# A change to a kernel

A Trainium2 kernel in raw Bass. Each change is traced through the code before it is run; then its result is given, and at the end why.

## The inputs

From the reference program:

~~~python
kernel_name = 'mk_cond_seq_d2_seqx_r8_66cf1c'
~~~

The reference program's inputs, by name, type and shape:

~~~text
x: float32 [32, 128, 128]
cond_256: float32 [32, 32]
fside_BxS_0: float32 [32, 128]
L0_cond_norm_w: float32 [128, 32]
L0_cond_up_w: float32 [1024, 128]
L0_cond_down_w: float32 [128, 512]
L1_cond_W_t1: float32 [128, 32]
L1_cond_b_t1: float32 [128]
L1_cond_W_t2: float32 [128, 128]
L1_cond_b_t2: float32 [128]
L1_cond_W_c: float32 [768, 128]
L1_cond_b_c: float32 [768]
L1_cond_W_qkv: float32 [384, 128]
L1_cond_b_qkv: float32 [384]
L1_cond_W_o: float32 [128, 128]
L1_cond_b_o: float32 [128]
L1_cond_W_f1: float32 [512, 128]
L1_cond_b_f1: float32 [512]
L1_cond_W_f2: float32 [128, 512]
L1_cond_b_f2: float32 [128]
~~~

## The kernel

This version passes the check below. Parts that the changes do not touch are left out, as marked.

~~~python
from contextlib import ExitStack
import numpy as np
import concourse.bass as bass
from concourse import mybir
F32 = mybir.dt.float32
BF16 = mybir.dt.bfloat16
ALU = mybir.AluOpType
ACT = mybir.ActivationFunctionType
X_AXIS = mybir.AxisListType.X
P = 128
B = 32
D = 128
C = 32
FF = 512
FC = FF // P
NH = 16
DH = D // NH
GRP = 4
GT = GRP * P
NG = B // GRP
NQ = 4
HQ = NH // NQ
VW = 32
Q_PART = [0, 0, 0, 1, 1, 2]
K_PART = [0, 1, 2, 0, 1, 0]
K_MAX = DH * len(Q_PART)
K_EXP = K_MAX + 3
BF16_ONES = float(np.array([0x3F803F80], np.uint32).view(np.float32)[0])
ROUND = 1.5 * 2.0 ** 23
EARLY = dict(up=2 * FF, down=FF, eye=P, scale_fside=B, b_t1=1, b_t2=1, t2=D)
LATE = dict(cw=6 * D, b_c=6, wq=D, wk=D, wv=D, wo=D, f1=FF, f2=FF, b_q=1, b_k=1, b_v=1, b_o=1,
            b_f1=FC, b_f2=1)
def columns(widths):
    at, out = 0, {}
    for name, w in widths.items():
        out[name] = (at, at + w)
        at += w
    return out, at
EARLY_AT, EARLY_W = columns(EARLY)
LATE_AT, LATE_W = columns(LATE)
class Count:
    def __init__(self, eng, i, width):
        self.eng, self.i, self.width, self.kept = eng, i, width, {}
        self.static = isinstance(i, int)
    def at(self, c, times=1, plus=0, now=False):
        by, add = self.width * times, c * times + plus
        if self.static:
            return by * self.i + add
        if (by, add) not in self.kept:
            self.kept[by, add] = self.eng.snap(self.i * by + add)
            if now:
                self.eng.to_reg(self.kept[by, add])
        return self.kept[by, add]
    def per(self, width):
        other = Count(self.eng, self.i, width)
        other.kept = self.kept
        return other
    def live(self, c, total):
        return not self.static or 0 <= self.width * self.i + c < total
def passes(eng, width, first, last, total, body):
    for i in range(first):
        body(Count(eng, i, width))
    with eng.Fori(first, last) as i:
        body(Count(eng, i, width))
    for i in range(last, total):
        body(Count(eng, i, width))
def build(nc, x, early, late, cond, out):
    x_d = x.rearrange("b t d -> t b d")
    out_d = out.rearrange("b t d -> t b d")
    with ExitStack() as ctx:
        def sb(name, shape, dt=F32):
            return ctx.enter_context(nc.sbuf_tensor(name, shape, dt))
        def sem(name):
            return ctx.enter_context(nc.semaphore(name))
        def sems(name, n):
            return [sem(f"{name}{k}") for k in range(n)]
# ... lines 77 to 80 left out
        def we(name):
            a, b = EARLY_AT[name]
            return w_early[:, a:b]
        def wl(name):
            a, b = LATE_AT[name]
            return w_late[:, a:b]
        eye = we("eye")
# ... lines 88 to 117 left out
        stats = sb("stats", [P, GRP, 6])
        mv = sb("mv", [P, GRP, 2])
        var_e = sb("var_e", [P, GRP])
        rstd = sb("rstd", [P, GRP])
        xc = sb("xc", [P, GRP, D])
        xn = sb("xn", [P, GRP, D])
        h1T = sb("h1T", [D, GRP, P])
        q_f = sb("q_f", [D, GT])
        k_f = sb("k_f", [D, GT])
        q_rest = sb("q_rest", [D, GT])
        k_rest = sb("k_rest", [D, GT])
        q_part = sb("q_part", [D, 3, GT], BF16)
        k_part = sb("k_part", [D, 3, GT], BF16)
        q_st = [sb(f"q_st{n}", [64, NH, GT], BF16) for n in range(2)]
        k_st = [sb(f"k_st{n}", [64, NH, GT], BF16) for n in range(2)]
        v_aug = sb("v_aug", [P, 2, GRP, NH, VW])
        mx = sb("mx", [P, 2, NH])
        m_rest = sb("m_rest", [P, NH])
# ... lines 136 to 139 left out
        o_inv = sb("o_inv", [P, NQ, HQ])
        o_tok = sb("o_tok", [P, NQ, HQ, DH])
        oT = sb("oT", [D, B * P])
        projT = sb("projT", [D, GRP, P])
# ... lines 144 to 146 left out
        psum = ctx.enter_context(nc.psum_tensor("psum", [P, 8, 512], F32))
        def bank(n):
            return psum[:, n, :]
        x_loaded, early_loaded, late_loaded, cond_loaded = sem("x_loaded"), sem("early_loaded"), sem("late_loaded"), sem("cond_loaded")
        const_set, half_set, eye_b_set, kv_const_set = sem("const_set"), sem("half_set"), sem("eye_b_set"), sem("kv_const_set")
        scale0_mm, scale0_set, t1_mm, t1_set, t2_mm, t2_set, c_set, mods_mm, mods_set = (
            sem(n) for n in ("scale0_mm", "scale0_set", "t1_mm", "t1_set", "t2_mm", "t2_set", "c_set", "mods_mm", "mods_set"))
        wabs_set, wabs_mm, wstep_set, winv_set, wrnd_set, wint_set, wtern_set, wternT_mm, wternT_set = (
            sem(n) for n in ("wabs_set", "wabs_mm", "wstep_set", "winv_set", "wrnd_set", "wint_set", "wtern_set", "wternT_mm", "wternT_set"))
        ssq_act, ssq_dve, ms_set, rstd0_set = sem("ssq_act"), sem("ssq_dve"), sem("ms_set"), sem("rstd0_set")
        a_xn, a_xT, a_h0T, a_gate_mm, a_val_mm, a_gate, a_hid, a_amax, a_qstep, a_qscale, a_ystep, a_hrnd, a_hint, a_hintT_mm, a_hintT, a_y_mm, a_x1 = (
            sem("a_" + n) for n in ("xn", "xT", "h0T", "gate_mm", "val_mm", "gate", "hid", "amax", "qstep", "qscale", "ystep", "hrnd", "hint", "hintT_mm", "hintT", "y_mm", "x1"))
        g_stats, g_mv, g_var, g_rstd, g_xc, g_xn, g_xT, g_h1T, g_q_mm, g_k_mm, g_v_mm, g_q, g_k, g_v, g_split = (
            sem("g_" + n) for n in ("stats", "mv", "var", "rstd", "xc", "xn", "xT", "h1T", "q_mm", "k_mm", "v_mm", "q", "k", "v", "split"))
        g_q_split, g_k_split, q_stacked, k_stacked = sem("g_q_split"), sem("g_k_split"), sem("q_stacked"), sem("k_stacked")
        b_s, b_max, b_s2, b_exp, b_av = (sems("b_" + n, NQ) for n in ("s", "max", "s2", "exp", "av"))
        b_m1, b_mrest, b_m2, b_m, b_mT_mm, b_mT, m_stacked, b_oraw, b_o4, b_oinv, b_otok, b_oT_mm, b_oT = (
            sem("b_" + n) for n in ("m1", "mrest", "m2", "m", "mT_mm", "mT", "m_stacked", "oraw", "o4", "oinv", "otok", "oT_mm", "oT"))
        c_proj_mm, c_proj, c_res_mm, c_x2, c_stats, c_mv, c_var, c_rstd, c_xc, c_xn, c_xT, c_h2T, c_f2_mm, c_yT, c_y_mm, c_out, stored = (
            sem("c_" + n) for n in ("proj_mm", "proj", "res_mm", "x2", "stats", "mv", "var", "rstd", "xc", "xn", "xT", "h2T", "f2_mm", "yT", "y_mm", "out", "stored"))
        c_f1_mm, c_gelu = sems("c_f1_mm", FC), sems("c_gelu", FC)
        block = ctx.enter_context(nc.Block())
        def mm(o, w, m, start=True, stop=True):
            return nc.tensor.matmul(o, w, m, start=start, stop=stop)
        def tile_cols(t, off, n=1):
            return t[:, off:off + n * D] if isinstance(off, int) else t[:, bass.ds(off, n * D)]
        def col(t, c):
            return t[:, c:c + 1] if isinstance(c, int) else t[:, bass.ds(c, 1)]
        @block.sync
        def _(sp):
            sp.dma_start(w_cond[:, :], cond).then_inc(cond_loaded, 16)
            for g in range(0, NG, 2):
                sp.dma_start(x_tok[:, g * GT:(g + 2) * GT], x_d[:, g * GRP:(g + 2) * GRP, :]).then_inc(x_loaded, 16)
            sp.dma_start(w_late[:, :], late).then_inc(late_loaded, 16)
            def stack_q(g, rows):
                for r in rows:
                    sp.dma_start(q_st[g % 2][DH * r:DH * r + DH, :, :], q_part[:, Q_PART[r], :]).then_inc(q_stacked, 16)
            def stack_k(g, rows):
                for r in rows:
                    sp.dma_start(k_st[g % 2][DH * r:DH * r + DH, :, :], k_part[:, K_PART[r], :]).then_inc(k_stacked, 16)
            def attention(t):
                two = t.per(2)
                for j in range(8):
                    b = j - 8
                    g = (j + 1) // 4 - 1
                    stacks = two.live(g, NG)
                    def send_max():
                        if t.live(b + 1, B):
                            n = (b + 1) % 8
                            transposed = t.at(b + 2, now=True)
                            sp.wait_ge(b_mT, transposed)
                            sp.dma_start(q_st[n // 4][K_MAX:K_EXP, :, (n % 4) * P:(n % 4 + 1) * P],
                                         m_T[:, n % 2, :]).then_inc(m_stacked, 16)
                    if j % 4 == 3:
                        send_max()
                        if stacks:
                            ready, exps_done = two.at(g + 1, now=True), t.at(b + 1, now=True)
                            sp.wait_ge(g_q, ready)
                            if two.live(g - 2, NG):
                                sp.wait_ge(b_s2[3], exps_done)
                            stack_q(g, [0, 1, 2])
                    elif j % 4 == 0:
                        if stacks:
                            ready = two.at(g + 1, now=True)
                            sp.wait_ge(g_q_split, ready)
                            stack_q(g, [3])
                        send_max()
                        if stacks:
                            stack_q(g, [4, 5])
                            sp.wait_ge(g_k, ready)
                            stack_k(g, [0, 3, 5])
                    elif j % 4 == 1:
                        if stacks:
                            ready = two.at(g + 1, now=True)
                            sp.wait_ge(g_k_split, ready)
                            stack_k(g, [1])
                        send_max()
                        if stacks:
                            stack_k(g, [4, 2])
                    else:
                        send_max()
            sp.wait_ge(kv_const_set, 4)
            passes(sp, 8, 2, 4, 5, attention)
            def store(t):
                if t.live(-3, NG):
                    g = t.at(-3, GRP, now=True)
                    sp.wait_ge(c_out, t.at(-2))
                    dst = out_d[:, g:g + GRP, :] if t.static else out_d[:, bass.ds(g, GRP), :]
                    sp.dma_start(dst, out_t[:, :, :]).then_inc(stored, 16)
            passes(sp, 1, 4, 8, NG + 3, store)
            sp.wait_ge(stored, 16 * NG)
        @block.tensor
        def _(pe):
            pe.wait_ge(cond_loaded, 16)
# ... lines 241 to 260 left out
            def gated_mlp(t):
                for j in range(4):
# ... lines 263 to 268 left out
                    if t.live(j, B):
                        pe.wait_ge(a_xn, t.at(j + 1))
                        if t.live(j - 1, B):
                            pe.wait_ge(a_h0T, t.at(j))
                        nc.tensor.transpose(bank(0)[:, 0:P], xn0[:, j % 2, :], eye).then_inc(a_xT, 1)
                    if t.live(j - 3, B):
                        n = (j - 3) % 2
# ... lines 276 to 297 left out
            def scores(c, q, sem_, k_rows, base):
                qs, ks, t0 = q_st[c // 4], k_st[c // 4], (c % 4) * P
                for h in range(HQ):
                    qh, kh = qs[0:k_rows, q * HQ + h, t0:t0 + P], ks[0:k_rows, q * HQ + h, t0:t0 + P]
                    w, m = (qh, kh) if k_rows == K_MAX else (kh, qh)
                    last = mm(bank(base + q % 2)[:, h * P:(h + 1) * P], w, m)
                last.then_inc(sem_, 1)
            def attention(t):
                two = t.per(2)
                for j in range(8):
                    b, pb = j - 8, j - 6
                    on, pre = t.live(b, B), t.live(pb, B)
                    g = j // 4
                    def exp_pass(q):
                        if not on:
                            return
                        if q == 0:
                            pe.wait_ge(m_stacked, t.at(b + 1, 16))
                        if q >= 2:
                            pe.wait_ge(b_exp[q - 2], t.at(b + 1))
                        if q == 1 and t.live(b - 2, B):
                            pe.wait_ge(b_oT, t.at(b - 1))
                        scores(b % 8, q, b_s2[q], K_EXP, 2)
                    def max_pass(q):
                        if not pre:
                            return
                        if q == 0 and j % 4 == 2:
                            pe.wait_ge(q_stacked, two.at(g, 16 * len(Q_PART)))
                            pe.wait_ge(k_stacked, two.at(g, 16 * len(K_PART)))
                        if q >= 2:
                            pe.wait_ge(b_max[q - 2], t.at(pb + 1))
                        elif t.live(pb - 1, B):
                            pe.wait_ge(b_max[q + 2], t.at(pb))
                        scores(pb % 8, q, b_s[q], K_MAX, 0)
                    def weigh(q):
                        if not on:
                            return
                        pe.wait_ge(b_exp[q], t.at(b + 1))
                        if q == 0 and j % 4 == 0:
                            pe.wait_ge(g_v, two.at(g - 1))
                        for r in range(HQ):
                            last = mm(bank(4)[VW * r:VW * (r + 1), q * P:(q + 1) * P],
                                      v_aug[:, g % 2, b % 4, q * HQ + r, :], probs[:, q, r, :])
                        last.then_inc(b_av[q], 1)
                    def to_tokens(c):
                        pe.wait_ge(b_oraw, t.at(c + 1))
                        for s in range(NQ):
                            last = nc.tensor.transpose(bank(5)[:, s * P:(s + 1) * P], o_raw[:, s, :], eye)
                        last.then_inc(b_o4, 1)
                    def to_features(c):
                        pe.wait_ge(b_otok, t.at(c + 1))
                        nc.tensor.transpose(bank(7)[:, 0:P], o_tok[:, :, :, :].rearrange("p a b c -> p (a b c)"), eye).then_inc(b_oT_mm, 1)
                    exp_pass(0)
                    exp_pass(1)
                    max_pass(0)
                    if t.live(b + 1, B):
                        pe.wait_ge(b_m, t.at(b + 2))
                    max_pass(1)
                    if t.live(b + 1, B):
                        nc.tensor.transpose(bank(7).bitcast(BF16)[0:3 * NH, 0:P],
                                            m_part[:, (b + 1) % 2, :, :].rearrange("p a h -> p (a h)"),
                                            eye_b[:, :]).then_inc(b_mT_mm, 1)
                    if t.live(b - 1, B):
                        to_tokens(b - 1)
                    exp_pass(2)
                    if j % 4 == 2 and two.live(g, NG):
                        pe.wait_ge(g_h1T, two.at(g + 1))
                        mm(bank(6), wl("wq"), h1T[:, :, :]).then_inc(g_q_mm, 1)
                    if j % 4 == 3 and two.live(g, NG):
                        pe.wait_ge(g_q, two.at(g + 1))
                        mm(bank(6), wl("wk"), h1T[:, :, :]).then_inc(g_k_mm, 1)
                    if j % 4 == 1 and two.live(g - 1, NG):
                        pe.wait_ge(g_k, two.at(g))
                        for s in range(GRP):
                            last = mm(bank(6)[:, s * D:(s + 1) * D], h1T[:, s, :], wl("wv"))
                        last.then_inc(g_v_mm, 1)
                    weigh(0)
                    max_pass(2)
                    exp_pass(3)
                    weigh(1)
                    max_pass(3)
                    if t.live(b - 1, B):
                        if t.live(b + 1, B):
                            pe.wait_ge(b_mT, t.at(b + 2))
                        to_features(b - 1)
                    weigh(2)
                    if j % 4 == 1 and two.live(g, NG):
                        pe.wait_ge(g_xn, two.at(g + 1))
                        if two.live(g - 1, NG):
                            pe.wait_ge(g_v, two.at(g))
                        for s in range(GRP):
                            last = nc.tensor.transpose(bank(6)[:, s * P:(s + 1) * P], xn[:, s, :], eye)
                        last.then_inc(g_xT, 1)
                    weigh(3)
                    if t.static and t.i == B // 8 and j == 7:
                        to_tokens(b)
                        pe.wait_ge(b_oT, t.at(b))
                        to_features(b)
            passes(pe, 8, 2, 4, 5, attention)
            pe.wait_ge(b_oT, B)
            def mlp(t):
                def up(f):
                    if t.live(-2, NG):
                        if f == 0:
                            pe.wait_ge(c_h2T, t.at(-1))
                        if f >= 2:
                            pe.wait_ge(c_gelu[f - 2], t.at(-1))
                        elif t.live(-3, NG):
                            pe.wait_ge(c_gelu[f + 2], t.at(-2))
                        mm(bank(2 + f % 2), wl("f1")[:, f * P:(f + 1) * P], h2T).then_inc(c_f1_mm[f], 1)
                h2T = h1T[:, :, :]
                if t.live(0, NG):
                    if t.live(-1, NG):
                        pe.wait_ge(c_proj, t.at(0))
                    mm(bank(0), wl("wo"), tile_cols(oT, t.at(0, GT), GRP)).then_inc(c_proj_mm, 1)
                up(0)
                up(1)
# ... lines 415 to 444 left out
        def _(act):
            act.dma_start(w_early[:, :], early).then_inc(early_loaded, 16)
            act.wait_ge(t1_mm, 1)
            act.wait_ge(early_loaded, 16)
            nc.scalar.activation(t1[:, :], bank(1)[:, 0:B], ACT.Silu, bias=we("b_t1")).then_inc(t1_set, 1)
            act.wait_ge(t2_set, 1)
            nc.scalar.activation(c_act[:, :], t2[:, :], ACT.Silu).then_inc(c_set, 1)
            act.wait_ge(x_loaded, 16 * (NG // 2))
            with act.Fori(0, B // 2) as i:
                nc.scalar.activation(tile_cols(oT, i * D), tile_cols(x_tok, i * D), ACT.Square,
                                     accum_out=col(ssq, i)).then_inc(ssq_act, 1)
            def gated_mlp(t):
                for j in range(4):
                    if t.live(j - 1, B):
                        n = (j - 1) % 2
                        act.wait_ge(a_gate_mm, t.at(j))
                        if t.live(j - 3, B):
                            act.wait_ge(a_hid, t.at(j - 2))
                        nc.scalar.activation(gate[:, n, :], bank(1 + n), ACT.Gelu).then_inc(a_gate, 1)
                    if t.live(j, B):
                        act.wait_ge(a_xT, t.at(j + 1))
                        if t.live(j - 2, B):
                            act.wait_ge(a_val_mm, t.at(j - 1))
                        nc.scalar.activation(h0T[:, j % 2, :], bank(0)[:, 0:P], ACT.Copy,
                                             scale=col(scale0, t.at(j))).then_inc(a_h0T, 1)
                    if t.live(j - 2, B):
                        n = (j - 2) % 2
                        act.wait_ge(a_qscale, t.at(j - 1))
                        if t.live(j - 4, B):
                            act.wait_ge(a_hint, t.at(j - 3))
                        nc.scalar.activation(hrnd[:, n, :], hid[:, n, :], ACT.Copy, bias=ROUND,
                                             scale=qscale[:, (j - 2) % 4:(j - 2) % 4 + 1]).then_inc(a_hrnd, 1)
            act.wait_ge(scale0_set, 1)
            passes(act, 4, 2, 8, 9, gated_mlp)
            act.wait_ge(late_loaded, 16)
            def attention(t):
                two = t.per(2)
                for j in range(8):
# ... lines 483 to 485 left out
                    def save_raw(c):
                        act.wait_ge(b_av[3], t.at(c + 1))
                        nc.scalar.copy(o_raw[:, :, :].rearrange("p a b -> p (a b)"), bank(4)).then_inc(b_oraw, 1)
                    def save_features(c):
                        act.wait_ge(b_oT_mm, t.at(c + 1))
                        nc.scalar.activation(tile_cols(oT, t.at(c, P)), bank(7)[:, 0:P], ACT.Identity,
                                             bias=wl("b_v")).then_inc(b_oT, 1)
                    def exps(q):
                        act.wait_ge(b_s2[q], t.at(b + 1))
                        nc.scalar.activation(probs[:, q, :, :].rearrange("p a b -> p (a b)"), bank(2 + q % 2), ACT.Exp,
                                             scale=DH ** -0.5).then_inc(b_exp[q], 1)
                    if t.live(b - 1, B):
                        save_raw(b - 1)
                    if on:
                        exps(0)
                    if t.live(b + 1, B):
                        act.wait_ge(b_mT_mm, t.at(b + 2))
                        nc.scalar.copy(m_T[:, (b + 1) % 2, :], bank(7).bitcast(BF16)[0:3 * NH, 0:P]).then_inc(b_mT, 1)
                    if on:
                        exps(1)
                        exps(2)
                    def project(name, mm_done, full, part, split, stacked, done):
                        act.wait_ge(mm_done, two.at(g + 1))
                        if two.live(g - 1, NG):
                            act.wait_ge(split, two.at(g))
                            act.wait_ge(stacked, two.at(g, 16 * 6))
                        nc.scalar.activation(full[:, :], bank(6), ACT.Identity, bias=wl(name))
                        nc.scalar.activation(part[:, 0, :], bank(6), ACT.Identity, bias=wl(name)).then_inc(done, 1)
                    if j % 4 == 3 and two.live(g, NG):
                        project("b_k", g_k_mm, k_f, k_part, g_k_split, k_stacked, g_k)
                    if on:
                        exps(3)
                    if t.live(b - 1, B):
                        save_features(b - 1)
                    if j % 4 == 1 and two.live(g, NG):
                        act.wait_ge(g_xT, two.at(g + 1))
                        if t.static and t.i == 0 and j == 1:
                            act.wait_ge(mods_set, 6)
                        for s in range(GRP):
                            last = nc.scalar.activation(h1T[:, s, :], bank(6)[:, s * P:(s + 1) * P], ACT.Identity,
                                                        bias=col(mods[:, 1, :], t.at(4 * g + s)), scale=col(mods[:, 0, :], t.at(4 * g + s)))
                        last.then_inc(g_h1T, 1)
                    if j % 4 == 2 and two.live(g, NG):
                        project("b_q", g_q_mm, q_f, q_part, g_q_split, q_stacked, g_q)
                    if t.static and t.i == B // 8 and j == 7:
                        save_raw(b)
                        save_features(b)
            passes(act, 8, 2, 4, 5, attention)
            def mlp(t):
                if t.live(-2, NG):
                    for f in range(FC):
                        act.wait_ge(c_f1_mm[f], t.at(-1))
                        if f == 0 and t.live(-3, NG):
                            act.wait_ge(c_f2_mm, t.at(-2))
                        nc.scalar.activation(g_act[:, f, :], bank(2 + f % 2), ACT.Gelu_apprx_tanh,
                                             bias=wl("b_f1")[:, f:f + 1]).then_inc(c_gelu[f], 1)
            passes(act, 1, 4, 8, NG + 3, mlp)
        @block.vector
        def _(dve):
# ... lines 545 to 550 left out
            dve.wait_ge(early_loaded, 16)
            v.tensor_copy(eye_b[:, :], eye).then_inc(eye_b_set, 1)
            v.tensor_reduce(w_abs[:, :], we("down"), X_AXIS, ALU.add, apply_absolute_value=True).then_inc(wabs_set, 1)
            dve.wait_ge(scale0_mm, 1)
            v.tensor_scalar(scale0[:, :], bank(0)[:, 0:B], 1.0, None, ALU.add).then_inc(scale0_set, 1)
            dve.wait_ge(wabs_mm, 1)
            v.tensor_scalar(w_step[:, :], bank(2)[:, 0:1], 1.0 / (D * FF), 1e-5, ALU.mult, ALU.max).then_inc(wstep_set, 1)
            dve.wait_ge(wstep_set, 1)
            v.reciprocal(w_inv[:, :], w_step[:, :]).then_inc(winv_set, 1)
            dve.wait_ge(winv_set, 1)
            v.tensor_scalar(w_rnd[:, :], we("down"), w_inv[:, :], ROUND, ALU.mult, ALU.add).then_inc(wrnd_set, 1)
            dve.wait_ge(wrnd_set, 1)
            v.tensor_scalar(w_int[:, :], w_rnd[:, :], -ROUND, 1.0, ALU.add, ALU.min).then_inc(wint_set, 1)
            dve.wait_ge(wint_set, 1)
            v.tensor_scalar(w_tern[:, :], w_int[:, :], -1.0, None, ALU.max).then_inc(wtern_set, 1)
            dve.wait_ge(t2_mm, 1)
            v.scalar_tensor_tensor(t2[:, :], bank(3)[:, 0:B], we("b_t2"), we("scale_fside"), ALU.add, ALU.add).then_inc(t2_set, 1)
            dve.wait_ge(wternT_mm, 1)
            v.tensor_copy(w_ternT[:, :, :].rearrange("p a b -> p (a b)"), bank(4).bitcast(BF16)[:, 0:FF]).then_inc(wternT_set, 1)
            dve.wait_ge(x_loaded, 16 * (NG // 2))
            for b in range(B // 2, B):
                v.tensor_tensor_reduce(tile_cols(oT, b * D), tile_cols(x_tok, b * D), tile_cols(x_tok, b * D), 1.0, 0.0,
                                       ALU.mult, ALU.add, col(ssq, b)).then_inc(ssq_dve, 1)
            dve.wait_ge(ssq_dve, B // 2)
            dve.wait_ge(ssq_act, B // 2)
            v.tensor_scalar(ms[:, :], ssq[:, :], 1.0 / D, 1e-6, ALU.mult, ALU.add).then_inc(ms_set, 1)
            dve.wait_ge(mods_mm, 1)
            dve.wait_ge(late_loaded, 16)
            for n in range(6):
                v.tensor_scalar(mods[:, n, :], bank(5)[:, n * B:(n + 1) * B], wl("b_c")[:, n:n + 1], None, ALU.add).then_inc(mods_set, 1)
            def gated_mlp(t):
                for j in range(4):
# ... lines 583 to 597 left out
                    if t.live(j - 4, B):
# ... lines 599 to 601 left out
                        dve.wait_ge(a_ystep, t.at(j - 3))
                        v.scalar_tensor_tensor(xs, bank(6)[:, 0:D], ystep[:, m:m + 1], xs, ALU.mult, ALU.add).then_inc(a_x1, 1)
                    if t.live(j - 1, B):
                        m = (j - 1) % 4
# ... lines 606 to 608 left out
                        v.reciprocal(qscale[:, m:m + 1], qstep[:, m:m + 1]).then_inc(a_qscale, 1)
                        v.tensor_scalar(ystep[:, m:m + 1], qstep[:, m:m + 1], w_step[:, :], None, ALU.mult).then_inc(a_ystep, 1)
            passes(dve, 4, 2, 8, 9, gated_mlp)
            dve.wait_ge(a_x1, B)
            def attention(t):
                two = t.per(2)
                for j in range(8):
# ... lines 616 to 618 left out
                    def maxima(q):
                        if pre:
                            dve.wait_ge(b_s[q], t.at(pb + 1))
                            v.tensor_reduce(mx[:, pb % 2, q * HQ:(q + 1) * HQ], bank(q % 2).rearrange("p (h k) -> p h k", h=HQ),
                                            X_AXIS, ALU.max).then_inc(b_max[q], 1)
                    def normalize(c):
                        heads = bank(5).rearrange("p (q r c) -> p q r c", q=NQ, c=VW)
                        dve.wait_ge(b_o4, t.at(c + 1))
                        v.reciprocal(o_inv[:, :, :], heads[:, :, :, DH]).then_inc(b_oinv, 1)
                        dve.wait_ge(b_oinv, t.at(c + 1))
                        v.tensor_tensor(o_tok[:, :, :, :].rearrange("p q r c -> p (q r) c"),
                                        bank(5).rearrange("p (h c) -> p h c", c=VW)[:, :, 0:DH],
                                        o_inv[:, :, :].rearrange("p q r -> p (q r)").unsqueeze(2).to_broadcast([P, NH, DH]),
                                        ALU.mult).then_inc(b_otok, 1)
                    maxima(0)
                    maxima(1)
                    if t.live(b - 1, B):
                        normalize(b - 1)
                    if j % 4 == 0 and two.live(g, NG):
                        if two.live(g - 1, NG):
                            dve.wait_ge(g_xn, two.at(g))
                        for s in range(GRP):
                            v.bn_stats(stats[:, s, :], tile_cols(x_tok, t.at(j + s, D)))
                        v.drain()
                        for s in range(GRP):
                            last = v.bn_aggr(mv[:, s, :], stats[:, s, :])
                        last.then_inc(g_mv, 1)
                    if j % 4 == 1 and two.live(g - 1, NG):
                        dve.wait_ge(g_v_mm, two.at(g))
                        if t.static and t.i == 0:
                            dve.wait_ge(kv_const_set, 4)
                        v.tensor_copy(v_aug[:, (g - 1) % 2, :, :, 0:DH].rearrange("p s h d -> p (s h) d"),
                                      bank(6).rearrange("p (sh d) -> p sh d", d=DH)).then_inc(g_v, 1)
                    maxima(2)
                    maxima(3)
                    if pre:
                        m, parts = mx[:, pb % 2, :], m_part[:, pb % 2, :, :]
                        dve.wait_ge(b_max[3], t.at(pb + 1))
                        v.tensor_scalar(parts[:, 0, :], m, -1.0, None, ALU.mult).then_inc(b_m1, 1)
                        dve.wait_ge(b_m1, t.at(pb + 1))
                        v.scalar_tensor_tensor(m_rest[:, :], m, -1.0, parts[:, 0, :], ALU.mult, ALU.subtract).then_inc(b_mrest, 1)
                        dve.wait_ge(b_mrest, t.at(pb + 1))
                        v.tensor_copy(parts[:, 1, :], m_rest[:, :]).then_inc(b_m2, 1)
                        dve.wait_ge(b_m2, t.at(pb + 1))
                        v.tensor_tensor(parts[:, 2, :], m_rest[:, :], parts[:, 1, :], ALU.subtract).then_inc(b_m, 1)
                    if t.static and t.i == B // 8 and j == 7:
                        normalize(b)
            passes(dve, 8, 2, 4, 5, attention)
            def mlp(t):
                bo, bf2 = wl("b_o"), wl("b_f2")
                if t.live(0, NG):
                    dve.wait_ge(c_proj_mm, t.at(1))
                    for s in range(GRP):
                        last = v.tensor_scalar(projT[:, s, :], bank(0)[:, s * P:(s + 1) * P], bo,
                                               col(mods[:, 4, :], t.at(0, GRP, s)), ALU.add, ALU.mult)
                    last.then_inc(c_proj, 1)
                    xs = tile_cols(x_tok, t.at(0, GT), GRP)
                    dve.wait_ge(c_res_mm, t.at(1))
                    if t.live(-1, NG):
                        dve.wait_ge(c_xn, t.at(0))
                    v.tensor_tensor(xs, bank(1), xs, ALU.add).then_inc(c_x2, 1)
                    v.drain()
                    for s in range(GRP):
                        v.bn_stats(stats[:, s, :], tile_cols(x_tok, t.at(0, GT, s * D)))
                    v.drain()
                    for s in range(GRP):
                        last = v.bn_aggr(mv[:, s, :], stats[:, s, :])
                    last.then_inc(c_mv, 1)
                if t.live(-1, NG):
                    dve.wait_ge(c_xT, t.at(0))
                    for s in range(GRP):
                        last = v.tensor_scalar(h1T[:, s, :], bank(4)[:, s * P:(s + 1) * P],
                                               col(mods[:, 2, :], t.at(-1, GRP, s)), col(mods[:, 3, :], t.at(-1, GRP, s)),
                                               ALU.mult, ALU.add)
                    last.then_inc(c_h2T, 1)
                if t.live(-3, NG):
# ... lines 695 to 697 left out
                    v.tensor_tensor(out_t[:, :, :].rearrange("p a b -> p (a b)"), bank(6),
                                    tile_cols(x_tok, t.at(-3, GT), GRP), ALU.add).then_inc(c_out, 1)
                if t.live(-2, NG):
                    dve.wait_ge(c_f2_mm, t.at(-1))
# ... lines 702 to 707 left out
        def _(pool):
            p = nc.gpsimd
            for n in range(2):
                p.memset(k_st[n][32:64, :, :].rearrange("p h t -> p (h t)").bitcast(F32), BF16_ONES).then_inc(kv_const_set, 1)
                pool.wait_ge(kv_const_set, n + 1)
            p.memset(v_aug[:, :, :, :, :].rearrange("p n s h c -> p (n s h c)"), 0.0).then_inc(kv_const_set, 1)
            pool.wait_ge(kv_const_set, 3)
            p.memset(v_aug[:, :, :, :, DH:DH + 1].rearrange("p n s h c -> p (n s h) c"), 1.0).then_inc(kv_const_set, 1)
            pool.wait_ge(half_set, 4)
            pool.wait_ge(ms_set, 1)
            p.tensor_tensor(rstd0[:, :], ms[:, :], half[:, :], ALU.pow).then_inc(rstd0_set, 1)
            pool.wait_ge(rstd0_set, 1)
            def gated_mlp(t):
                for j in range(4):
                    if t.live(j, B):
                        if t.live(j - 2, B):
                            pool.wait_ge(a_xT, t.at(j - 1))
                        p.tensor_tensor(xn0[:, j % 2, :], tile_cols(x_tok, t.at(j, D)),
                                        col(rstd0, t.at(j)).to_broadcast([P, D]), ALU.mult).then_inc(a_xn, 1)
                    if t.live(j - 2, B):
                        n = (j - 2) % 2
                        pool.wait_ge(a_hrnd, t.at(j - 1))
                        if t.live(j - 4, B):
                            pool.wait_ge(a_hintT_mm, t.at(j - 3))
                        p.tensor_tensor(hint[:, n, :], hrnd[:, n, :], round_c[:, :].to_broadcast([P, FF]), ALU.subtract).then_inc(a_hint, 1)
            passes(pool, 4, 2, 8, 9, gated_mlp)
            def normalize(t, off, mv_set, var_set, rstd_set, xc_set, xn_set, n):
                p.tensor_tensor(var_e[:, :], mv[:, :, 1], eps_c[:, :].to_broadcast([P, GRP]), ALU.add).then_inc(var_set, 1)
                p.tensor_tensor(xc[:, :, :], tile_cols(x_tok, off, GRP).rearrange("p (s d) -> p s d", s=GRP),
                                mv[:, :, 0].unsqueeze(2).to_broadcast([P, GRP, D]), ALU.subtract).then_inc(xc_set, 1)
                pool.wait_ge(var_set, n)
                p.tensor_tensor(rstd[:, :], var_e[:, :], half[:, 0:GRP], ALU.pow).then_inc(rstd_set, 1)
                pool.wait_ge(rstd_set, n)
                pool.wait_ge(xc_set, n)
                p.tensor_tensor(xn[:, :, :], xc[:, :, :], rstd[:, :].unsqueeze(2).to_broadcast([P, GRP, D]), ALU.mult).then_inc(xn_set, 1)
            def attention(t):
                two = t.per(2)
                for j in range(8):
                    g = j // 4
                    if j % 4 == 0 and two.live(g, NG):
                        pool.wait_ge(g_mv, two.at(g + 1))
                        if two.live(g - 1, NG):
                            pool.wait_ge(g_xT, two.at(g))
                        normalize(t, two.at(g, GT), g_mv, g_var, g_rstd, g_xc, g_xn, two.at(g + 1))
                    if j % 4 == 3 and two.live(g, NG):
                        for full, part, rest, ready, done in ((q_f, q_part, q_rest, g_q, g_q_split), (k_f, k_part, k_rest, g_k, g_k_split)):
                            pool.wait_ge(ready, two.at(g + 1))
                            p.tensor_tensor(rest[:, :], full[:, :], part[:, 0, :], ALU.subtract).then_inc(g_split, 1)
                            k = 4 if full is k_f else 2
                            pool.wait_ge(g_split, two.at(g, 4, k - 1))
                            p.tensor_tensor(part[:, 1, :], rest[:, :], zero_c[:, :].to_broadcast([P, GT]), ALU.add).then_inc(g_split, 1)
                            pool.wait_ge(g_split, two.at(g, 4, k))
                            p.tensor_tensor(part[:, 2, :], rest[:, :], part[:, 1, :], ALU.subtract).then_inc(done, 1)
            passes(pool, 8, 2, 4, 5, attention)
            def mlp(t):
                if t.live(0, NG):
                    pool.wait_ge(c_mv, t.at(1))
                    if t.live(-1, NG):
                        pool.wait_ge(c_xT, t.at(0))
                    normalize(t, t.at(0, GT), c_mv, c_var, c_rstd, c_xc, c_xn, t.at(1))
            passes(pool, 1, 4, 8, NG + 3, mlp)
def kernel(**inputs):
    import concourse.bacc as bacc
    from concourse.bass_utils import run_bass_kernel_spmd
    a = {k: np.asarray(v) for k, v in inputs.items()}
    W = lambda n: a["L1_cond_" + n]
    by_dim = lambda m: m.reshape(NH, DH, -1).transpose(1, 0, 2).reshape(D, -1)
    cols = lambda v, n=1: v.reshape(n, P).T
    wq, wk, wv = W("W_qkv").reshape(3, D, D)
    bq, bk, bv = W("b_qkv").reshape(3, D)
    f2 = W("W_f2").T.reshape(FC, P, D).transpose(1, 0, 2).reshape(P, FF)
    early = np.concatenate([a["L0_cond_up_w"].T, a["L0_cond_down_w"], np.eye(P, dtype=np.float32), a["fside_BxS_0"].T,
                            cols(W("b_t1")), cols(W("b_t2")), W("W_t2").T], axis=1)
    late = np.concatenate([W("W_c").T, cols(W("b_c"), 6), by_dim(wq).T, by_dim(wk).T, wv.T, W("W_o").T, W("W_f1").T, f2,
# ... lines 782 to 786 left out
    args = [nc.dram_tensor(n, v.shape, mybir.dt.from_np(v.dtype), kind="ExternalInput").ap() for n, v in arrays.items()]
    out = nc.dram_tensor("out", (B, P, D), F32, kind="ExternalOutput").ap()
# ... lines 789 to 792 left out
~~~

## The check

Each version is built for the chip and then run in the instruction-level simulator with its race detector on. The run must end, and the outputs must be finite and agree with the reference within bounds. A version can fail by a data race, a semaphore race, a deadlock, NaN or inf, wrong values, a read of memory that it has not written, or a refusal by the build. The simulator fills memory that was never written with NaN and refuses most reads of bytes that still belong to an earlier tile.

## Change 1, to the kernel above

~~~diff
--- before.py
+++ after.py
@@ -156,8 +156,8 @@
         ssq_act, ssq_dve, ms_set, rstd0_set = sem("ssq_act"), sem("ssq_dve"), sem("ms_set"), sem("rstd0_set")
         a_xn, a_xT, a_h0T, a_gate_mm, a_val_mm, a_gate, a_hid, a_amax, a_qstep, a_qscale, a_ystep, a_hrnd, a_hint, a_hintT_mm, a_hintT, a_y_mm, a_x1 = (
             sem("a_" + n) for n in ("xn", "xT", "h0T", "gate_mm", "val_mm", "gate", "hid", "amax", "qstep", "qscale", "ystep", "hrnd", "hint", "hintT_mm", "hintT", "y_mm", "x1"))
-        g_stats, g_mv, g_var, g_rstd, g_xc, g_xn, g_xT, g_h1T, g_q_mm, g_k_mm, g_v_mm, g_q, g_k, g_v, g_split = (
-            sem("g_" + n) for n in ("stats", "mv", "var", "rstd", "xc", "xn", "xT", "h1T", "q_mm", "k_mm", "v_mm", "q", "k", "v", "split"))
+        g_stats, g_mv, g_var, g_rstd, g_xc, g_xn, g_xT, g_h1T, g_q_mm, g_k_mm, g_v_mm, g_q, g_k, g_q0, g_k0, g_v, g_split = (
+            sem("g_" + n) for n in ("stats", "mv", "var", "rstd", "xc", "xn", "xT", "h1T", "q_mm", "k_mm", "v_mm", "q", "k", "q0", "k0", "v", "split"))
         g_q_split, g_k_split, q_stacked, k_stacked = sem("g_q_split"), sem("g_k_split"), sem("q_stacked"), sem("k_stacked")
         b_s, b_max, b_s2, b_exp, b_av = (sems("b_" + n, NQ) for n in ("s", "max", "s2", "exp", "av"))
         b_m1, b_mrest, b_m2, b_m, b_mT_mm, b_mT, m_stacked, b_oraw, b_o4, b_oinv, b_otok, b_oT_mm, b_oT = (
@@ -201,7 +201,7 @@
                         send_max()
                         if stacks:
                             ready, exps_done = two.at(g + 1, now=True), t.at(b + 1, now=True)
-                            sp.wait_ge(g_q, ready)
+                            sp.wait_ge(g_q0, ready)
                             if two.live(g - 2, NG):
                                 sp.wait_ge(b_s2[3], exps_done)
                             stack_q(g, [0, 1, 2])
@@ -213,7 +213,7 @@
                         send_max()
                         if stacks:
                             stack_q(g, [4, 5])
-                            sp.wait_ge(g_k, ready)
+                            sp.wait_ge(g_k0, ready)
                             stack_k(g, [0, 3, 5])
                     elif j % 4 == 1:
                         if stacks:
@@ -350,28 +350,35 @@
                     exp_pass(0)
                     exp_pass(1)
                     max_pass(0)
+                    max_pass(1)
+                    if t.live(b - 1, B):
+                        to_tokens(b - 1)
                     if t.live(b + 1, B):
                         pe.wait_ge(b_m, t.at(b + 2))
-                    max_pass(1)
+                    exp_pass(2)
                     if t.live(b + 1, B):
                         nc.tensor.transpose(bank(7).bitcast(BF16)[0:3 * NH, 0:P],
                                             m_part[:, (b + 1) % 2, :, :].rearrange("p a h -> p (a h)"),
                                             eye_b[:, :]).then_inc(b_mT_mm, 1)
-                    if t.live(b - 1, B):
-                        to_tokens(b - 1)
-                    exp_pass(2)
                     if j % 4 == 2 and two.live(g, NG):
                         pe.wait_ge(g_h1T, two.at(g + 1))
                         mm(bank(6), wl("wq"), h1T[:, :, :]).then_inc(g_q_mm, 1)
                     if j % 4 == 3 and two.live(g, NG):
                         pe.wait_ge(g_q, two.at(g + 1))
                         mm(bank(6), wl("wk"), h1T[:, :, :]).then_inc(g_k_mm, 1)
-                    if j % 4 == 1 and two.live(g - 1, NG):
+                    if j % 4 == 0 and two.live(g - 1, NG):
                         pe.wait_ge(g_k, two.at(g))
                         for s in range(GRP):
                             last = mm(bank(6)[:, s * D:(s + 1) * D], h1T[:, s, :], wl("wv"))
                         last.then_inc(g_v_mm, 1)
                     weigh(0)
+                    if j % 4 == 1 and two.live(g, NG):
+                        pe.wait_ge(g_xn, two.at(g + 1))
+                        if two.live(g - 1, NG):
+                            pe.wait_ge(g_v, two.at(g))
+                        for s in range(GRP):
+                            last = nc.tensor.transpose(bank(6)[:, s * P:(s + 1) * P], xn[:, s, :], eye)
+                        last.then_inc(g_xT, 1)
                     max_pass(2)
                     exp_pass(3)
                     weigh(1)
@@ -381,13 +388,6 @@
                             pe.wait_ge(b_mT, t.at(b + 2))
                         to_features(b - 1)
                     weigh(2)
-                    if j % 4 == 1 and two.live(g, NG):
-                        pe.wait_ge(g_xn, two.at(g + 1))
-                        if two.live(g - 1, NG):
-                            pe.wait_ge(g_v, two.at(g))
-                        for s in range(GRP):
-                            last = nc.tensor.transpose(bank(6)[:, s * P:(s + 1) * P], xn[:, s, :], eye)
-                        last.then_inc(g_xT, 1)
                     weigh(3)
                     if t.static and t.i == B // 8 and j == 7:
                         to_tokens(b)
@@ -504,15 +504,17 @@
                     if on:
                         exps(1)
                         exps(2)
-                    def project(name, mm_done, full, part, split, stacked, done):
-                        act.wait_ge(mm_done, two.at(g + 1))
+                    if j % 4 == 3 and two.live(g, NG):
+                        act.wait_ge(g_k_mm, two.at(g + 1))
                         if two.live(g - 1, NG):
-                            act.wait_ge(split, two.at(g))
-                            act.wait_ge(stacked, two.at(g, 16 * 6))
-                        nc.scalar.activation(full[:, :], bank(6), ACT.Identity, bias=wl(name))
-                        nc.scalar.activation(part[:, 0, :], bank(6), ACT.Identity, bias=wl(name)).then_inc(done, 1)
-                    if j % 4 == 3 and two.live(g, NG):
-                        project("b_k", g_k_mm, k_f, k_part, g_k_split, k_stacked, g_k)
+                            act.wait_ge(g_k_split, two.at(g))
+                        nc.scalar.activation(k_f[:, :], bank(6), ACT.Identity, bias=wl("b_k")).then_inc(g_k, 1)
+                    if j % 4 == 0 and two.live(g - 1, NG):
+                        act.wait_ge(g_v_mm, two.at(g))
+                        if t.static and t.i == 0:
+                            act.wait_ge(kv_const_set, 4)
+                        nc.scalar.copy(v_aug[:, (g - 1) % 2, :, :, 0:DH].rearrange("p s h d -> p (s h) d"),
+                                       bank(6).rearrange("p (sh d) -> p sh d", d=DH)).then_inc(g_v, 1)
                     if on:
                         exps(3)
                     if t.live(b - 1, B):
@@ -526,7 +528,10 @@
                                                         bias=col(mods[:, 1, :], t.at(4 * g + s)), scale=col(mods[:, 0, :], t.at(4 * g + s)))
                         last.then_inc(g_h1T, 1)
                     if j % 4 == 2 and two.live(g, NG):
-                        project("b_q", g_q_mm, q_f, q_part, g_q_split, q_stacked, g_q)
+                        act.wait_ge(g_q_mm, two.at(g + 1))
+                        if two.live(g - 1, NG):
+                            act.wait_ge(g_q_split, two.at(g))
+                        nc.scalar.activation(q_f[:, :], bank(6), ACT.Identity, bias=wl("b_q")).then_inc(g_q, 1)
                     if t.static and t.i == B // 8 and j == 7:
                         save_raw(b)
                         save_features(b)
@@ -643,12 +648,6 @@
                         for s in range(GRP):
                             last = v.bn_aggr(mv[:, s, :], stats[:, s, :])
                         last.then_inc(g_mv, 1)
-                    if j % 4 == 1 and two.live(g - 1, NG):
-                        dve.wait_ge(g_v_mm, two.at(g))
-                        if t.static and t.i == 0:
-                            dve.wait_ge(kv_const_set, 4)
-                        v.tensor_copy(v_aug[:, (g - 1) % 2, :, :, 0:DH].rearrange("p s h d -> p (s h) d"),
-                                      bank(6).rearrange("p (sh d) -> p sh d", d=DH)).then_inc(g_v, 1)
                     maxima(2)
                     maxima(3)
                     if pre:
@@ -661,6 +660,14 @@
                         v.tensor_copy(parts[:, 1, :], m_rest[:, :]).then_inc(b_m2, 1)
                         dve.wait_ge(b_m2, t.at(pb + 1))
                         v.tensor_tensor(parts[:, 2, :], m_rest[:, :], parts[:, 1, :], ALU.subtract).then_inc(b_m, 1)
+                    for step, ready, full, part, split, stacked, done in (
+                            (2, g_q, q_f, q_part, g_q_split, q_stacked, g_q0), (3, g_k, k_f, k_part, g_k_split, k_stacked, g_k0)):
+                        if j % 4 == step and two.live(g, NG):
+                            dve.wait_ge(ready, two.at(g + 1))
+                            if two.live(g - 1, NG):
+                                dve.wait_ge(split, two.at(g))
+                                dve.wait_ge(stacked, two.at(g, 16 * 6))
+                            v.tensor_copy(part[:, 0, :], full[:, :]).then_inc(done, 1)
                     if t.static and t.i == B // 8 and j == 7:
                         normalize(b)
             passes(dve, 8, 2, 4, 5, attention)
@@ -750,7 +757,7 @@
                             pool.wait_ge(g_xT, two.at(g))
                         normalize(t, two.at(g, GT), g_mv, g_var, g_rstd, g_xc, g_xn, two.at(g + 1))
                     if j % 4 == 3 and two.live(g, NG):
-                        for full, part, rest, ready, done in ((q_f, q_part, q_rest, g_q, g_q_split), (k_f, k_part, k_rest, g_k, g_k_split)):
+                        for full, part, rest, ready, done in ((q_f, q_part, q_rest, g_q0, g_q_split), (k_f, k_part, k_rest, g_k0, g_k_split)):
                             pool.wait_ge(ready, two.at(g + 1))
                             p.tensor_tensor(rest[:, :], full[:, :], part[:, 0, :], ALU.subtract).then_inc(g_split, 1)
                             k = 4 if full is k_f else 2
~~~

### Trace

1. Hunks in order.
 - `g_q0`, `g_k0` are added to both lists (17 targets, 17 names).
 - SP waits `g_q0` and `g_k0` instead of `g_q` and `g_k` before the first Q and K stacks.
 - PE: `max_pass(1)` and `to_tokens(b - 1)` move ahead of the `b_m` wait; `exp_pass(2)` moves ahead of the `m_part` transpose (bank 7); the V matmul (bank 6) moves from j%4==1 to 0; the `xn` transpose (bank 6) moves to just after `weigh(0)`.
 - ACT: `project` goes; ACT writes only `k_f`/`q_f`, and takes the V copy into `v_aug` at j%4==0.
 - DVE: loses the V copy; at steps 2 and 3 it copies `q_f`/`k_f` into part 0 of `q_part`/`k_part`, incrementing `g_q0`/`g_k0`.
 - Pool waits `g_q0`, `g_k0`.
 Partly left out: attention, gated_mlp, kernel, mlp; the hidden attention lines stand before names (`g`, `on`, `pre`) that the old code used too.

2. Who writes part 0 before its readers? ACT writes `q_f` and increments `g_q`; DVE does `dve.wait_ge(ready, two.at(g + 1))`, copies and increments `g_q0`; SP and Pool wait `g_q0`. For i=0, j=2, g=0 each value is 1; for i=3, j=6, g=1 it is 8. Pool also reads `q_f`, ordered through ACT, DVE, Pool. The K chain has the same form at j%4==3. The producer precedes each reader.

3. Can an old stack or split still read the buffers being overwritten? For group 2i at j=2, DVE waits `g_q_split` ≥ 2i and `q_stacked` ≥ 192i. Six DMAs of 16 make 96 per group, so 192i is the full total of 2i groups. No later Q stack can add to it early, since `stack_q` for this group waits `g_q0`. Pool writes parts 1 and 2 only after `g_q0`, so it inherits the `q_stacked` wait that ACT used to supply. `q_f` itself is overwritten after ACT's `g_q_split` wait, which follows Pool's read and, through `g_q0`, DVE's read. For K, `k_stacked` and `g_k_split` do the same. All WAR edges remain.

4. Bank 6 sequence within one group, g=0:
 - j=1: PE waits `g_xn` 2i+1 and `g_v` 2i, then transposes; ACT reads and increments `g_h1T`.
 - j=2: PE waits `g_h1T` 2i+1 and writes Q; ACT reads once, `g_q`.
 - j=3: PE waits `g_q` 2i+1 and writes K; ACT reads once, `g_k`.
 - j=4: g=1, PE waits `g_k`, `two.at(1)` = 2i+1, writes V; ACT waits `g_v_mm` 2i+1, reads, `g_v`.
 - j=5: the next transposes wait `g_v` 2i+1.
 With one ACT read per projection, the increment on that read covers the bank. The Trainium skill's PSUM page calls for guarding by bank and quadrant; every handover here is guarded by a wait on the reader.

5. Is `h1T` free when ACT rewrites it at j=5? ACT itself waited `g_v_mm` at j=4, after the wv matmuls, the last readers. Later, mlp on DVE no longer holds that wait, but PE waits `g_v` ≥ 8 in `weigh(0)` at i=4, j=4, and DVE's `c_xT` wait comes through PE after that. Ordered.

6. `v_aug` slots. At j=0 ACT writes slot 1 for group 2i-1, previously group 2i-3, pairs 8i-12 to 8i-9. At that step `save_raw(b - 1)`, with b-1 = 8i-9, already waited `b_av[3]` ≥ 8i-8, so pair 8i-9 is weighed completely. Meanwhile PE reads slot 0, pair 8i-8, having waited `g_v` ≥ 2i-1. Different slots. Readers of group 2i-1 begin at j=4, where `two.at(0)` = 2i. The first ACT write is i=0, j=4; there `t.i == 0` adds `kv_const_set` ≥ 4, covering the zeros and ones. Last group: i=4, j=0 gives group 7 and `g_v` 8, needed at j=4. Shapes are [128, 64, 8] on both sides, fp32, and ACT may read PSUM.

7. Does the reordered PE queue wait in a circle? At a live j:
 - `max_pass(1)` needs `b_max[3]` of the previous pair, from DVE's previous step.
 - `to_tokens(b-1)` needs `b_oraw`, ACT's first item of the step.
 - `b_m` ≥ b+2 is pair b+1, finished in DVE's previous step before its new part copy.
 - `exp_pass(2)` needs `b_exp[0]`; ACT does `exps(0)` before it waits `b_mT_mm`.
 So the transpose behind `exp_pass(2)` is reached, ACT continues, and `exp_pass(3)` obtains `b_exp[1]`.

8. Could DVE stall at its new end-of-step wait? At j=2 it waits `g_q`. ACT gets there after `exps(3)` and `save_features(b-1)`; PE needs for these only `b_max[0]`, `b_max[1]` and `b_otok`, all from earlier in DVE's same step. At j=3 it waits `g_k`; PE needs `g_q` (ACT j=2), then ACT needs `g_k_mm` and the older `g_k_split`. The older stacks end at SP j=1, whose waits are `g_k_split` from Pool's previous j%4==3 and `b_mT` of j=1. No edge points forward.

9. SP and Pool: SP at j=4 waits `g_q_split` before `send_max`. Pool makes it from `g_q0` of DVE j=2; PE needs that `m_stacked` only at j=5. SP at j=5 waits `g_k_split`, from `g_k0` of DVE j=3; DVE j=3 does not need it. PE j=1 waits `g_xn`, Pool j=0, from DVE's `g_mv` at j=0; Pool's earlier `g_k0` wait came from DVE j=7 of the previous trip. No cycle appears.

10. Banks and buffers around the moved PE code.
 - Bank 7: the m transpose follows `exp_pass(1)`, whose `b_oT` ≥ b-1 wait covers `save_features(b-2)`; `to_features` still waits `b_mT`.
 - Bank 5: `to_features(b-2)` waited `b_otok`, so DVE has left it.
 - Bank 4: `to_tokens` still precedes `weigh(0)`, so `b_oraw` covers the copy.
 - Bank 1: `max_pass(1)` has its own `b_max[3]` wait, so losing the `b_m` wait ahead of it exposes nothing; at the first trip (j=6, i=0) b+1 = -1 and that wait did not exist.
 - `m_part[b%2]` is rewritten at j only after DVE's `maxima(3)`, whose matmuls follow the j-1 transpose.

11. Numbers: part 0 is now the bf16 rounding of `q_f`, and Pool subtracts that same part 0, so the three parts still sum to `q_f`. An fp32-to-bf16 `tensor_copy` between SBUF buffers is the form already used for `eye_b` and a listed VectorE cast.

12. Builder limits: two semaphores bring the visible total to about 126, below the 256 on the core, of which some are reserved. DVE gains two snapped counts, keys (192, 0) and (192, 96), which ACT loses; ACT still keeps more distinct counts than DVE.

13. Weighing: no fault found. The riskiest new access is ACT's `v_aug` write one step earlier, closed by `act.wait_ge(b_av[3], t.at(c + 1))` in `save_raw` together with `g_v_mm`; next is DVE's part-0 overwrite, closed by `dve.wait_ge(stacked, two.at(g, 16 * 6))`. The forecast is that the version passes.

Verdict before the run: it passes the check (chance of passing: 90 in 100).

### Result

The version passed the check.

## Why change 1 passed

A near version failed with a data race:

~~~text
PsumBankConflict: PSUM bank conflict (core 0): Activation READ(psum) and the earlier DVE READ(psum) both use PSUM bank 6, partitions 0-31, and nothing orders them: the earlier instruction is DVE instruction #287 and engine Activation is only synchronized with DVE instructions through #286.
[cut]
~~~

From that version to this one (the hunks that bear on the fault; one other is left out):

~~~diff
--- before.py
+++ after.py
@@ -366,9 +366,7 @@
                     if j % 4 == 3 and two.live(g, NG):
                         pe.wait_ge(g_q, two.at(g + 1))
-                        pe.wait_ge(g_q0, two.at(g + 1))
                         mm(bank(6), wl("wk"), h1T[:, :, :]).then_inc(g_k_mm, 1)
                     if j % 4 == 0 and two.live(g - 1, NG):
                         pe.wait_ge(g_k, two.at(g))
-                        pe.wait_ge(g_k0, two.at(g))
                         for s in range(GRP):
                             last = mm(bank(6)[:, s * D:(s + 1) * D], h1T[:, s, :], wl("wv"))
@@ -652,13 +650,4 @@
                         last.then_inc(g_mv, 1)
                     maxima(2)
-                    for step, bias, mm_done, part, split, stacked, done in (
-                            (2, "b_q", g_q_mm, q_part, g_q_split, q_stacked, g_q0),
-                            (3, "b_k", g_k_mm, k_part, g_k_split, k_stacked, g_k0)):
-                        if j % 4 == step and two.live(g, NG):
-                            dve.wait_ge(mm_done, two.at(g + 1))
-                            if two.live(g - 1, NG):
-                                dve.wait_ge(split, two.at(g))
-                                dve.wait_ge(stacked, two.at(g, 16 * 6))
-                            v.tensor_scalar(part[:, 0, :], bank(6), wl(bias), None, ALU.add).then_inc(done, 1)
                     maxima(3)
                     if pre:
@@ -672,4 +661,12 @@
                         dve.wait_ge(b_m2, t.at(pb + 1))
                         v.tensor_tensor(parts[:, 2, :], m_rest[:, :], parts[:, 1, :], ALU.subtract).then_inc(b_m, 1)
+                    for step, ready, full, part, split, stacked, done in (
+                            (2, g_q, q_f, q_part, g_q_split, q_stacked, g_q0), (3, g_k, k_f, k_part, g_k_split, k_stacked, g_k0)):
+                        if j % 4 == step and two.live(g, NG):
+                            dve.wait_ge(ready, two.at(g + 1))
+                            if two.live(g - 1, NG):
+                                dve.wait_ge(split, two.at(g))
+                                dve.wait_ge(stacked, two.at(g, 16 * 6))
+                            v.tensor_copy(part[:, 0, :], full[:, :]).then_inc(done, 1)
                     if t.static and t.i == B // 8 and j == 7:
                         normalize(b)
~~~

The easiest place to break was PSUM bank 6, shared by the transposes of `xn` and the Q, K and V products. Here only ACT reads it after each PE write. The Q read, `nc.scalar.activation(q_f[:, :], bank(6), ...).then_inc(g_q, 1)`, signals its own completion, and PE waits `g_q` before the K product overwrites the bank. DVE takes part 0 from SBUF instead: `dve.wait_ge(ready, two.at(g + 1))`, then `v.tensor_copy(part[:, 0, :], full[:, :])`.

The near version had DVE read the bank as well: `v.tensor_scalar(part[:, 0, :], bank(6), wl(bias), None, ALU.add)`, behind `mm_done`, the same PE signal that ACT waits on. PE waited for both readers, but nothing ordered them with each other. The message reports an Activation read of bank 6 and DVE instruction #287, with Activation synchronized only through #286; the pair is likely the `q_f` activation and the Q copy.

The rule comes from the message and from the Trainium skill's PSUM page: two engines' accesses to one bank and quadrant collide, reads against reads included. That page measured it on trn2. Neither version here was run on a chip (not run).

The trace in hindsight. The forecast was right. Step 4 decided it, with one ACT read per product and a wait on that reader; it did not ask about a second reading engine.

Step 8, "PE needs for these only `b_max[0]`, `b_max[1]` and `b_otok`", is false: PE also waits `b_max[2]`, `b_max[3]` and `b_m` from DVE's previous step, and ACT's `b_oraw`, `b_exp` and `b_mT`. None points forward to DVE's new wait.

Step 12, "DVE gains two snapped counts", is false by the printed lines: (192, 0), (192, 96) and (2, 2), so three.

The `c_xT` signal in step 5, ACT's `g` and `on`, and DVE's `g` and `pre`, rest on left-out lines. The pass settles, in the simulator, the doubts about cycles and snapped counts.

To carry over. When reads of a PSUM bank are split between ACT and DVE, check that the two readers are ordered with each other, not only that PE waits for both; having the second engine read an SBUF copy behind the first one's signal removes the shared bank.
